# A change to a kernel

A Trainium2 kernel in Tile. Each change is traced through the code before it is run; then its result is given, and at the end why.

## The inputs

From the reference program:

~~~python
kernel_name = 'mk_conv_attn_hybrid_d2_conv_nchw128_033b0d'
~~~

The reference program's inputs, by name, type and shape:

~~~text
x: float32 [32, 128, 56, 56]
L0_conv_Alpha: float32 [128, 1, 1]
L0_conv_M: float32 [128, 128, 3, 3]
L0_conv_Z: float32 [5, 128, 128, 3, 3]
L0_conv_rv: float32 [1, 5]
L1_attn_Wq: float32 [128, 128]
L1_attn_bq: float32 [128]
L1_attn_Wk: float32 [128, 128]
L1_attn_bk: float32 [128]
L1_attn_Wv: float32 [128, 128]
L1_attn_bv: float32 [128]
L1_ffn_router_w: float32 [128, 8]
L1_ffn_router_b: float32 [8]
L1_ffn_expert_w: float32 [8, 128, 128]
L1_ffn_expert_b: float32 [8, 128]
~~~

## The kernel

This version passes the check below. Parts that the changes do not touch are left out, as marked.

~~~python
from contextlib import ExitStack
import concourse.bass as bass
import concourse.tile as tile
from concourse import mybir
from concourse.masks import make_identity
from concourse._compat import with_exitstack
F32 = mybir.dt.float32
BF16 = mybir.dt.bfloat16
I32 = mybir.dt.int32
U32 = mybir.dt.uint32
AF = mybir.ActivationFunctionType
ALU = mybir.AluOpType
AX = mybir.AxisListType
PSUM = bass.MemoryType.PSUM
DRAM = bass.MemoryType.DRAM
C = 128
GROUP = 4
TAPS = 9
K_REP = 5
N_EXP = 8
# ... lines 21 to 23 left out
GN_PARTS = 7
ROWS = 8
PER = 4
WIDE = PER * C
ROW = C + 4
N_PAIR = N_EXP * (N_EXP - 1) // 2
GROUPS = (8, 8, 8, 4)
DENSE = (8, 8, 12, 12)
IN_ORDER = {
    mybir.EngineType.PE,
    mybir.EngineType.DVE,
    mybir.EngineType.Activation,
    mybir.EngineType.Pool,
    mybir.EngineType.SP,
}
RUN, RANK = 0.20, 0.10
# ... lines 40 to 50 stand in the diff
CHAINS = 3.0
LAG = 0.12
# ... lines 53 to 59 stand in the diff
        self.due, self.key, self.engine, self.work = due, key, engine, work
        self.do, self.args, self.delay, self.slack, self.lag = do, args, delay, slack, lag
        self.after, self.take, self.free = after, take, free
        self.done = None
def in_order(steps):
    followers, missing = {}, {}
    takers, freeing = {r: [] for r in ROOM}, {}
    for s in steps.values():
        before = {k for k in s.after if k in steps}
# ... lines 69 to 72 left out
        for ring, k in s.free:
# ... lines 74 to 80 left out
    def start_of(s):
        t = max(s.ready, clock[s.engine])
        for ring in s.take:
# ... lines 84 to 89 left out
    def urgency(s):
        empties = EMPTIES if any(r in BANKS for r, _ in s.free) else 0.0
        return s.due - empties - (CHAINS if s.lag else 0.0)
    order = []
    while len(order) < len(steps):
        best = None
        for engine, pool in waiting.items():
# ... lines 97 to 99 left out
            first = min(t for t, _ in starts)
            if best is None or first < best[0]:
                best = first, starts
        assert best is not None, [(s.key, [(r, takers[r][-ROOM[r]]) for r in s.take]) for pool in waiting.values() for s in pool]
        first, starts = best
        t, s = min(
            ((t, s) for t, s in starts if t <= first + AHEAD[s.engine]),
# ... lines 107 to 110 left out
        s.done = t + s.work + s.delay
        for ring in s.take:
            takers[ring].append(s.key)
        order.append(s)
        for f in followers.get(s.key, []):
            missing[f.key] -= 1
            same = f.engine == s.engine and (not s.delay or f.key[0] == s.key[0])
# ... lines 118 to 124 left out
def conv_attn_moe_kernel(
    ctx: ExitStack,
    tc: tile.TileContext,
    x: bass.AP,
    alpha: bass.AP,
    m_w: bass.AP,
    z_w: bass.AP,
    rv: bass.AP,
    w_q: bass.AP,
    b_q: bass.AP,
    w_k: bass.AP,
    b_k: bass.AP,
    w_v: bass.AP,
    b_v: bass.AP,
    router_w: bass.AP,
    router_b: bass.AP,
    expert_w: bass.AP,
    expert_b: bass.AP,
    out: bass.AP,
):
    nc = tc.nc
    n_img, _, height, width = x.shape
    n_tok = height * width
    n_conv = height // ROWS
    n_ck = -(-n_tok // C)
    def rows_of(c):
        return min(C, n_tok - c * C)
    blocks = [list(range(c, min(n_ck, c + PER))) for c in range(0, n_ck, PER)]
    n_blk = len(blocks)
    def cols_of(b):
        return blocks[b][0] * C, min(n_tok, (blocks[b][-1] + 1) * C)
    most = n_ck - min(DENSE)
    group_of, last_of = {}, []
    for g, n in enumerate(GROUPS):
        for _ in range(n):
            group_of[len(group_of)] = g
        last_of.append(len(group_of) - 1)
    group_rows = [n * (n_tok - k * C) for n, k in zip(GROUPS, DENSE)]
    region = max(group_rows) + C
    zero_row = N_PAIR * region
    n_list = 2
    assert max(group_rows) // C + N_PAIR <= n_list * C
    const = ctx.enter_context(tc.tile_pool(name="const", bufs=1))
    spool = ctx.enter_context(tc.tile_pool(name="spool", bufs=2))
    bpool = ctx.enter_context(tc.tile_pool(name="bpool", bufs=3))
    dpool = ctx.enter_context(tc.tile_pool(name="dpool", bufs=2, space=DRAM))
    ps = ctx.enter_context(tc.tile_pool(name="ps", bufs=5, space=PSUM))
    ps_acc = ctx.enter_context(tc.tile_pool(name="ps_acc", bufs=1, space=PSUM))
    ps_ff = ctx.enter_context(tc.tile_pool(name="ps_ff", bufs=2, space=PSUM))
    ident = const.tile([C, C], F32, name="ident")
    make_identity(nc, ident)
    ones = const.tile([C, C], F32, name="ones")
    nc.vector.memset(ones, 1.0)
    ones_h = const.tile([C, C], BF16, name="ones_h")
    nc.vector.memset(ones_h, 1.0)
    one_i = const.tile([C, 1], I32, name="one_i")
# ... lines 181 to 189 stand in the diff
    group_w = const.tile([C, C // GROUP, GROUP], F32, name="group_w")
    nc.vector.tensor_scalar(
        group_w,
        member.unsqueeze(2).to_broadcast([C, C // GROUP, GROUP]),
        1.0 / (GROUP * n_tok),
        None,
        ALU.mult,
    )
    group_w = group_w.rearrange("p g k -> p (g k)")
    wq_sb = const.tile([C, C], F32, name="wq_sb")
# ... lines 200 to 206 stand in the diff
    rv_bc = const.tile([C, K_REP], F32, name="rv_bc")
    ew_d = const.tile([C, N_EXP * C], F32, name="ew_d")
    ew_s = const.tile([C, N_EXP * C], F32, name="ew_s")
    rw_sb = const.tile([C, N_EXP], F32, name="rw_sb")
    rb_bc = const.tile([C, N_EXP], F32, name="rb_bc")
    n_g = 9 * N_EXP
    eb9 = spool.tile([n_g, C], F32, tag="bq_kv", name="eb9")
    eb_row = bpool.tile([1, N_EXP * C], F32, tag="gated", bufs=2, name="eb_row")
# ... lines 215 to 217 left out
    def by_chunk(name, *shape):
        both = [const.tile([C, *shape], F32, name=f"{name}{j}") for j in range(2)]
# ... lines 220 to 222 left out
    st1_all = by_chunk("st1", n_ck, 6)
    st2_all = by_chunk("st2", n_ck, 6)
    gate_all = const.tile([C, 2 * (n_blk + n_blk % 2) * N_EXP * PER], F32, name="gate")
    nc.gpsimd.memset(gate_all, 0.0)
    move_all = [const.tile([C, N_Q], F32, name=f"move{j}") for j in range(2)]
    y_all = [const.tile([C, PER, C + 1], F32, name=f"y{j}") for j in range(3)]
# ... lines 229 to 232 left out
    tok_all = [const.tile([C, n_ck, C + N_EXP], F32, name=f"tok{j}") for j in range(HELD)]
# ... lines 234 to 242 left out
    nc.scalar.dma_start(rv_bc, rv.to_broadcast([C, K_REP]))
# ... lines 244 to 247 left out
    def load_small():
# ... lines 249 to 251 left out
        nc.gpsimd.dma_start(bq_col, b_q.unsqueeze(1))
        nc.gpsimd.dma_start(bq_bc, b_q.unsqueeze(0).to_broadcast([C, C]))
        nc.gpsimd.dma_start(bk_bc, b_k.unsqueeze(0).to_broadcast([C, C]))
        nc.gpsimd.dma_start(bv_bc, b_v.unsqueeze(0).to_broadcast([C, C]))
        nc.gpsimd.dma_start(rw_sb, router_w)
        nc.gpsimd.dma_start(rb_bc, router_b.unsqueeze(0).to_broadcast([C, N_EXP]))
        nc.gpsimd.dma_start(ew_s.rearrange("d (e c) -> d e c", c=C), expert_w.rearrange("e d c -> d e c"))
        nc.gpsimd.dma_start(eb_row, expert_b.rearrange("e c -> (e c)").unsqueeze(0))
# ... lines 260 to 262 left out
    def weight_sum(k, part):
        cols = slice(part * 3 * C, (part + 1) * 3 * C)
        nc.vector.scalar_tensor_tensor(
            w_acc[:, cols], z_sb[k][:, cols], rv_bc[:, k : k + 1], w_acc[:, cols], ALU.mult, ALU.add
# ... lines 267 to 278 left out
    def prepare():
        centre = spool.tile([C, C], F32, tag="prod", bufs=1, name="centre")
        nc.vector.tensor_scalar(centre, ident, -1.0 / C, None, ALU.add)
        inv_c = spool.tile([1, C], F32, tag="rem", bufs=1, name="inv_c")
        nc.vector.memset(inv_c, 1.0 / C)
        def centred(w, dst, bias=None):
            p = ps.tile([C, w.shape[1]], F32, tag="ps", name="centred")
# ... lines 286 to 291 left out
        for j in range(0, N_EXP * C, WIDE):
            half = slice(j, j + WIDE)
            centred(ew_s[:, half], ew_d[:, half])
            centred(ew_s[:, half], ew_s[:, half], eb_row[:, half])
        p = ps.tile([C, C], F32, tag="ps", name="wq_t_ps")
        nc.tensor.transpose(p, wq_sb, ident)
# ... lines 298 to 300 left out
        nc.vector.tensor_mul(wv_bk, wv_sb, bk_bc)
        nc.vector.scalar_tensor_tensor(
            n_bkbv, bk_bc, float(n_tok), bv_bc, ALU.mult, ALU.mult
        )
        for e in range(N_EXP):
            nc.gpsimd.memset(rank[:, e : e + 1], float(N_EXP - e))
        nc.vector.tensor_reduce(
            masks, ident[:n_g, :n_g].rearrange("p (j r) -> p j r", j=3), AX.X, ALU.add
        )
        part = bpool.tile([n_g, C], BF16, tag="gt", bufs=2, name="part")
        eb_sum = spool.tile([n_g, C], F32, tag="bq_kv", name="eb_sum")
        nc.vector.memset(eb_sum, 0.0)
        for j in range(3):
            nc.vector.tensor_copy(part, eb9)
            nc.vector.scalar_tensor_tensor(
                eb_sum, part, masks[:, j : j + 1], eb_sum, ALU.mult, ALU.add
            )
            if j < 2:
                nc.vector.tensor_sub(eb9, eb9, part)
        nc.vector.tensor_copy(eb_w, eb_sum)
    before = const.tile([C, C], BF16, name="before")
    upto = const.tile([N_PAIR, N_PAIR], F32, name="upto")
    pair_no = const.tile([C, N_PAIR], F32, name="pair_no")
    pair_row = const.tile([C, N_PAIR], F32, name="pair_row")
    pair_w = const.tile([C, 2, N_PAIR], F32, name="pair_w")
# ... lines 326 to 331 stand in the diff
    n_part = C // 4 + 1
    count_h = const.tile([n_part, N_PAIR], BF16, name="count_h")
    both = const.tile([n_part, C], BF16, name="both")
    hot_all = const.tile([C, most, N_PAIR], BF16, name="hot")
    run_all = const.tile([C, most + 1, N_PAIR], BF16, name="run")
    def prepare_sorted():
        nc.gpsimd.memset(run_all[:, 0], 0.0)
        nc.vector.memset(both, 0.0)
# ... lines 340 to 344 left out
        )
        nc.gpsimd.memset(upto, 1.0)
        nc.gpsimd.affine_select(
            upto, upto, [[1, N_PAIR]], ALU.is_ge, 0.0, base=0, channel_multiplier=-1
        )
        for u in range(1, N_EXP):
            for v in range(u):
                p = u * (u - 1) // 2 + v
# ... lines 353 to 365 stand in the diff
        )
    steps = {}
    def at(due, key, engine, work, do, *args, after=(), take=(), free=(), delay=0.0, slack=0.0):
        if isinstance(work, float):
            steps[key] = Step(due, key, engine, work, do, args, after, take, free, delay, slack, 0.0)
            return
        running = []
        def go_on():
            if not running:
                running.append(do(*args))
            next(running[0], None)
        lag = LAG if isinstance(work, list) else 0.0
        for j, w in enumerate(work):
            last = j == len(work) - 1
            part = key if last else (*key, "part", j)
            steps[part] = Step(
                due, part, engine, w, go_on, (), [(*key, "part", j - 1)] if j else after,
                [] if j else take, free if last else [], delay if last else 0.0, slack, lag,
            )
# ... lines 385 to 387 left out
    def var_of(stats, var, name):
        mean_e, m2_e = stats[:, :, 1], stats[:, :, 2]
        mean_o, m2_o = stats[:, :, 4], stats[:, :, 5]
        diff = spool.tile([C, n_ck], F32, tag=f"diff{name}", bufs=1, name="diff")
        nc.vector.tensor_sub(diff, mean_e, mean_o)
        nc.vector.scalar_tensor_tensor(var, m2_e, C * LN_EPS, m2_o, ALU.add, ALU.add)
        yield
        nc.vector.scalar_tensor_tensor(diff, diff, 0.25, diff, ALU.mult, ALU.mult)
        yield
        nc.vector.scalar_tensor_tensor(var, var, 1.0 / C, diff, ALU.mult, ALU.add)
    def rstd_of(var, dst, name):
        square = spool.tile([C, n_ck], F32, tag=f"square{name}", bufs=1, name="square")
        shape = [C, n_ck]
        nc.vector.tensor_tensor(
            square.bitcast(I32),
            var.bitcast(I32),
            one_i.to_broadcast(shape),
# ... lines 405 to 407 left out
        nc.vector.tensor_tensor(
            dst.bitcast(I32), guess.to_broadcast(shape), square.bitcast(I32), ALU.subtract
        )
        for _ in range(NEWTON):
# ... lines 412 to 414 left out
            nc.vector.scalar_tensor_tensor(square, square, -0.5, var, ALU.mult, ALU.mult)
            yield
            nc.vector.scalar_tensor_tensor(dst, square, 1.5, dst, ALU.add, ALU.mult)
    def sent_from(i, g):
        if i < 0:
            return []
        if i not in group_of or blocks[g][0] < DENSE[group_of[i]]:
            return [("tt_turn", i, g)]
        return [("scatter", i, c) for c in blocks[g]]
    def last_units(i):
        return (last_dense(i) + 1) * N_EXP // 2 - 1
    def last_dense(i):
        return DENSE[group_of[i]] // PER - 1 if i in group_of else n_blk - 1
    def plan_image(i: int):
# ... lines 429 to 432 left out
        n_dense = DENSE[group_of[i]] if i in group_of else n_ck
        n_sort = n_ck - n_dense
# ... lines 435 to 478 left out
        for k in range(n_load):
            at(
# ... lines 481 to 485 left out
                delay=7.0 if i == 1 else 13.0 if i < HELD else LOAD_LANDS,
            )
        for j in range(GN_PARTS):
            rows = j * height // GN_PARTS, (j + 1) * height // GN_PARTS
# ... lines 490 to 506 left out
            cv = ps.tile([C, ROWS, width], F32, tag="ps", name=f"cv_{i}_{b}")
# ... lines 508 to 529 left out
        def to_tokens(g):
            p = ps.tile([C, PER, C], F32, tag="ps", name=f"xt_{i}_{g}")
            cs = blocks[g]
# ... lines 533 to 536 left out
        def to_tokens_out(g):
            cs = blocks[g]
# ... lines 539 to 555 left out
        for b in range(n_conv):
            at(
# ... lines 558 to 560 left out
                take=["ps"],
# ... lines 562 to 566 left out
        for g in range(n_blk):
            b = min(n_conv - 1, (cols_of(g)[1] - 1) // (ROWS * width))
            due = s + 4 + 5.5 * b
            share = len(blocks[g]) / PER
            at(
                due, ("xt", i, g), "PE", 0.45 * share, to_tokens, g,
                after=[("conv_add", i, b), ("xt", i, g - 1)] + sent_from(i - HELD, g),
                take=["ps"],
# ... lines 575 to 657 left out
        def bias(g):
            cs = blocks[g]
# ... lines 660 to 663 left out
        for g in range(n_blk):
# ... lines 665 to 669 left out
            at(
                s + 52 + 3.3 * g, ("gram", i, g), "PE", 0.90 * share, gram, g,
                after=[("scaled", i, g), ("gram", i, g - 1), ("kv_7", i - 1)],
                take=[] if g else ["acc"], free=[("y", ("scaled", i, g))],
# ... lines 674 to 682 left out
        for j, (engine, work, do) in enumerate(kv_steps, 1):
# ... lines 684 to 688 left out
            at(
                s + 75 + j, (f"kv_{j}", i), engine, work, do, after=after,
                take=["acc"] if engine == "PE" else [],
                free=[] if engine == "PE" else [("acc", (f"kv_{j - 1}", i))],
# ... lines 693 to 701 left out
        def project(j):
            cs = q_groups[j]
            p = ps.tile([C, Q_GROUP, N_Q], F32, tag="ps", name=f"q_{i}_{j}")
# ... lines 705 to 726 left out
        def project_add(j):
            qs = d.pop(("qs", j))
            cs = q_groups[j]
# ... lines 730 to 735 left out
        for j, cs in enumerate(q_groups):
# ... lines 737 to 746 left out
            at(
# ... lines 748 to 752 left out
                free=[("qs", ("project_out", i, j))],
# ... lines 754 to 795 left out
        def route_3():
# ... lines 797 to 809 left out
        def dense_gates():
# ... lines 811 to 818 left out
            for lo, hi, per in ((0, full, PER), (full, n_db, n - full * PER)):
                if lo == hi:
                    continue
                cs = slice(lo * PER, min(n, hi * PER))
                first, second = (
# ... lines 824 to 835 left out
            p = ps.tile([C, n_half, C], F32, tag="ps", name=f"gt_ps_{i}")
# ... lines 837 to 839 left out
        def gate_out():
            p = d["gt_ps"]
            per_j = max(1, n_half // 2)
            rows = C // 2 if n_half == 1 else C
# ... lines 844 to 869 left out
        def parts_store():
            parts = d["parts"]
            gb = dpool.tile([n_db, 3, N_EXP, WIDE], BF16, tag="gb", name=f"gb_{i}")
            rows = N_EXP * PER
            n_part = parts.shape[0]
            for b in range(n_db):
                h, lo = b * rows // n_part, b * rows % n_part
# ... lines 877 to 920 left out
        def to_channels(b):
            d["tt", b] = bpool.tile([C, WIDE], F32, tag="tt", bufs=4, name=f"tt_{i}_{b}")
            p = ps.tile([C, WIDE], F32, tag="ps", name=f"l_{i}_{b}")
            lo, hi = cols_of(b)
# ... lines 925 to 930 left out
        def to_channels_out(b):
            lo, hi = cols_of(b)
            nc.scalar.copy(d["tt", b][:, : hi - lo], d.pop(("l", b))[:, : hi - lo])
        def spread(b, k):
            n = cols_of(b)[1] - cols_of(b)[0]
            if k == 0:
                gt = bpool.tile([n_g, WIDE], BF16, tag="gt", bufs=2, name=f"gt_{i}_{b}")
                rows = d["gb"][b, :, :, :n].rearrange("j e t -> (j e) t")
# ... lines 939 to 957 left out
        def experts(b, k):
            n = cols_of(b)[1] - cols_of(b)[0]
            if k == 0:
                d["ff", b] = ps_ff.tile([C, WIDE], F32, tag="ff", name=f"ff_{i}_{b}")
                nc.tensor.matmul(
                    d["ff", b][:, :n], lhsT=eb_w, rhs=d.pop(("gt", b))[:, :n], start=True, stop=False
                )
            g = d.pop(("gated", b, k))
# ... lines 966 to 974 left out
        def finish(b):
            lo, hi = cols_of(b)
            t = d["tt", b][:, : hi - lo]
            nc.vector.tensor_add(t, t, d.pop(("ff", b))[:, : hi - lo])
        def store(b):
            lo, hi = cols_of(b)
            t = d.pop(("tt", b))[:, : hi - lo]
            nc.sync.dma_start(out[i].rearrange("c h w -> c (h w)")[:, lo:hi], t)
# ... lines 983 to 986 left out
        for b in dense_blocks:
            share = (cols_of(b)[1] - cols_of(b)[0]) / WIDE
            n = b * pairs
            at(
                begin + n * unit - 4, ("tt_turn", i, b), "PE", 0.45 * share, to_channels, b,
                after=[("project_add", i, c // Q_GROUP) for c in blocks[b]]
                + [("gated", i, n - 2), ("gate_turn", i)]
                + [("tt_turn", i, b - 1) if b else ("tt_turn", i - 1, last_dense(i - 1))],
                take=["ps", "tt"],
            )
            at(
                begin + n * unit - 3, ("tt_out", i, b), "ACT", 0.47 * share, to_channels_out, b,
                after=[("tt_turn", i, b)], free=[("ps", ("tt_turn", i, b))],
            )
            for k in range(pairs):
                n = b * pairs + k
                at(
                    begin + n * unit - 12, ("spread", i, n), "SP", 0.43 + 1.3 * (k == 0), spread, b, k,
                    after=[("gate_store", i), ("spread", i, n - 1), ("spread", i - 1, last_unit)]
                    + ([("parts_store", i)] if k == 0 else []),
                    take=["bc"] if k else ["bc", "gt"], delay=SPREAD_LANDS,
                )
                at(
                    begin + n * unit, ("gated", i, n), "DVE", 1.14 * share, gated, b, k,
                    after=[("spread", i, n), ("tt_out", i, b)]
                    + [("gated", i, n - 1) if n else ("gated", i - 1, last_unit)],
                    take=["gated"], free=[("bc", ("spread", i, n))], slack=0.5,
                )
                at(
# ... lines 1016 to 1018 left out
                    take=[] if k else ["ff"],
                    free=[("gated", ("gated", i, n))] + ([] if k else [("gt", ("spread", i, n))]),
                )
            at(
                begin + n * unit + 4, ("finish", i, b), "DVE", 0.60 * share, finish, b,
                after=[("experts", i, n)],
                free=[("ff", ("experts", i, b * pairs))],
            )
            at(
                begin + n * unit + 5, ("store", i, b), "SP", 0.43, store, b,
                after=[("finish", i, b)], free=[("tt", ("tt_turn", i, b))], delay=STORE_LANDS,
            )
# ... lines 1031 to 1043 stand in the diff
            nc.vector.tensor_tensor(low, best1, best2, ALU.min)
            yield
            nc.vector.scalar_tensor_tensor(pair, high, -3.0, high, ALU.add, ALU.mult)
            yield
            nc.vector.scalar_tensor_tensor(pair, pair, 0.5, low, ALU.mult, ALU.add)
            d["pair"] = pair
            yield
            mark = spool.tile([C, n_sort], F32, tag="mark", bufs=1, name=f"mark_{i}")
            nc.vector.tensor_add(mark, pair, no_row[:, most - n_sort :])
            yield
            shape = [C, n_sort, N_PAIR]
            nc.vector.tensor_tensor(
                hot,
                mark.unsqueeze(2).to_broadcast(shape),
                pair_no.unsqueeze(1).to_broadcast(shape),
                ALU.is_equal,
            )
        def run_on():
            with nc.allow_low_precision(reason="numbers up to the chunks of an image"):
                for c in range(n_sort):
                    nc.gpsimd.tensor_tensor(run[:, c + 1], run[:, c], hot[:, c], ALU.add)
        def places():
            p = ps.tile([C, 2, N_PAIR], F32, tag="ps", name=f"places_{i}")
            if not first_of_group:
                nc.tensor.matmul(
                    p,
                    lhsT=both,
                    rhs=count_h.unsqueeze(1).to_broadcast([n_part, 2, N_PAIR]),
# ... lines 1072 to 1074 left out
            for j, lhs in enumerate((before, ones_h)):
                nc.tensor.matmul(
                    p[:, j], lhsT=lhs, rhs=run[:, n_sort], start=first_of_group, stop=first_of_group or j == 1
                )
            d["places"] = p
        def count_on():
            nc.scalar.copy(counts, d["places"])
            nc.scalar.copy(count_h, d.pop("places")[:n_part, 1])
        def count_rest():
            last = slice(n_part - 1, n_part)
            nc.vector.tensor_sub(count_h[last], count[last], count_h[last])
        def ranks():
            shape = [C, n_sort, N_PAIR]
            d["own"] = spool.tile(shape, F32, tag="own", bufs=1, name=f"own_{i}")
            nc.gpsimd.tensor_tensor(
                d["own"], run[:, :n_sort], counts[:, 0].unsqueeze(1).to_broadcast(shape), ALU.add
# ... lines 1091 to 1097 stand in the diff
            yield
            d["row_no"] = spool.tile([C, n_sort], U32, tag="row_no", bufs=4, name=f"row_no_{i}")
# ... lines 1100 to 1106 stand in the diff
                return spool.tile(shape, F32, tag=tag, bufs=1, name=f"{tag}_{i}")
            swap, move_by, g, h, mean = (tmp(t) for t in ("swap", "move_by", "g", "h", "mean"))
            gate1, gate2, r2 = (d[k][:, sort] for k in ("gate1", "gate2", "r2"))
            row = d["tok"][:, sort, :]
            d["a"] = a = spool.tile(shape, F32, tag="a", name=f"a_{i}")
            nc.vector.tensor_tensor(swap, d["best2"][:, sort], d["best1"][:, sort], ALU.is_gt)
            nc.vector.tensor_sub(move_by, gate2, gate1)
            nc.vector.tensor_mul(a, d["var2"][:, sort], r2)
            nc.vector.tensor_add(mean, st2[:, sort, 1], st2[:, sort, 4])
            yield
            nc.vector.tensor_mul(move_by, move_by, swap)
            nc.vector.scalar_tensor_tensor(a, mean, -0.5, a, ALU.mult, ALU.add)
            yield
# ... lines 1120 to 1131 stand in the diff
        def row_add(c):
            n = rows_of(c)
            t = d["tok"][:n, c, :C]
            nc.scalar.activation(
                t, t, AF.Identity, bias=d["a"][:n, c - n_dense : c - n_dense + 1]
            )
        def scatter(c):
            n = rows_of(c)
            nc.gpsimd.nop()
            dma = nc.gpsimd.indirect_dma_start(
                out=groups[group]["rows"],
                out_offset=bass.IndirectOffsetOnAxis(
                    ap=d["row_no"][:n, c - n_dense : c - n_dense + 1], axis=0
                ),
                in_=d["tok"][:n, c, :ROW],
                in_offset=None,
            )
            alone(f"rows{group}", dma, in_turn(dma))
# ... lines 1150 to 1156 stand in the diff
            after=[("pair_of", i), ("places", i - 1), ("ranks", i - 1)],
        )
        at(
            s + 133, ("places", i), "PE", 0.25, places,
            after=[("run_on", i), ("count_rest", i - 1), ("list_1", group - 1)], take=["ps"],
        )
        at(
            s + 134, ("count_on", i), "ACT", 0.35, count_on,
            after=[("places", i), ("ranks", i - 1), ("list_1", group - 1)],
            free=[("ps", ("places", i))],
        )
        at(s + 135, ("count_rest", i), "DVE", 0.08, count_rest, after=[("count_on", i)])
        at(
            s + 135, ("ranks", i), "POOL", RANK * n_sort, ranks,
            after=[("count_on", i), ("row_numbers", i - 1)],
        )
        at(
            s + 137, ("row_numbers", i), "DVE", [0.033 * n_sort, 0.034 * n_sort, 0.09], row_numbers,
            after=[("ranks", i), ("scatter", i - 2, n_ck - 1)],
        )
        at(
            s + 135, ("row_scalars", i), "DVE", [0.37, 0.19, 0.18, 0.31], row_scalars,
            after=[("route_5", i), ("row_add", i - 2, n_ck - 1)],
        )
        for k, c in enumerate(range(n_dense, n_ck)):
            at(
                s + 138 + 2 * k, ("row_add", i, c), "ACT", 0.30, row_add, c,
                after=[("row_scalars", i), ("row_numbers", i), ("project_add", i, c // Q_GROUP)],
# ... lines 1185 to 1191 stand in the diff
        if first_of_group:
            at(
                s + 100, ("open", group), "SP", 0.2, open_group, group,
# ... lines 1195 to 1239 stand in the diff
            lo, hi = cols_of(b)
            d["o", b] = bpool.tile([C, WIDE], F32, tag="o", bufs=2, name=f"o_{i}_{b}")
            nc.scalar.copy(d["o", b][:, : hi - lo], d.pop(("back_ps", b))[:, : hi - lo])
        def back_store(b):
            lo, hi = cols_of(b)
            nc.sync.dma_start(
                out[i].rearrange("c h w -> c (h w)")[:, lo:hi], d.pop(("o", b))[:, : hi - lo]
# ... lines 1247 to 1273 stand in the diff
                after=[("back_turn", i, b)], take=["o"], free=[("ps", ("back_turn", i, b))],
            )
            at(
                due + each * k / n_sort + 8, ("back_store", i, b), "SP", 0.43, back_store, b,
                after=[("back_out", i, b)], free=[("o", ("back_out", i, b))], delay=STORE_LANDS,
            )
    groups = {}
    def alone(key, dma, keep=()):
        tc.declare_no_dep(dma.ins, group=key, keep=list(keep), reason="writes rows of its own")
        tc.add_to_no_dep_group(key, dma.ins)
    in_turn_dep = mybir.DependencyInfo(mybir.DependencyClass.Sync, mybir.DependencyReason.DATA)
    moved = []
    def in_turn(dma):
        before = moved[-IN_FLIGHT:][:1] if len(moved) >= IN_FLIGHT else []
        for b in before:
            tc.add_manual_dep(dma.ins, b.name, in_turn_dep, reason="few under way")
        moved.append(dma.ins)
        return before
    def tiles_of(g):
        return (group_rows[g] + N_PAIR * (C - 1)) // C
    def parts_of(g):
        return -(-quads_of(g) * PER // C)
    def quads_of(g):
        return -(-tiles_of(g) // PER)
    def tiles_due(g):
        return base(last_of[g]) + 195, TILE_PACE[g] * P * GROUPS[g] / quads_of(g)
    def gather_due(g):
        begin, each = tiles_due(g)
        return begin + each * quads_of(g) + 15, GATHER_PACE[g] * P
    def open_group(g):
        rows = dpool.tile([zero_row + C, ROW], F32, tag="rows", name=f"rows_{g}")
        groups[g] = dict(rows=rows)
        alone(f"rows{g}", nc.sync.dma_start(rows[zero_row : zero_row + C, :], zeros))
    def list_1(g):
        d = groups[g]
        n_tiles = spool.tile([C, N_PAIR], F32, tag="n_tiles", bufs=1, name=f"n_tiles_{g}")
        ends = spool.tile([1, N_PAIR], F32, tag="ends", bufs=1, name=f"ends_{g}")
        d["ends"] = spool.tile([1, N_PAIR], I32, tag="ends_i", bufs=1, name=f"ends_i_{g}")
        diag = spool.tile([N_PAIR, N_PAIR], F32, tag="diag", bufs=1, name=f"diag_{g}")
        col = spool.tile([N_PAIR, 1], F32, tag="col", bufs=1, name=f"col_{g}")
        nc.vector.tensor_scalar(
            n_tiles, count, 1.0 / C, (C - 1.0) / (2 * C), ALU.mult, ALU.add
        )
        nc.vector.tensor_tensor(ends, count[:1], pair_row[:1], ALU.add)
        yield
        nc.vector.tensor_scalar(n_tiles, n_tiles, MAGIC, None, ALU.add)
        nc.vector.tensor_copy(d["ends"], ends)
        yield
        nc.vector.tensor_scalar(n_tiles, n_tiles, -MAGIC, None, ALU.add)
        yield
        nc.vector.tensor_mul(diag, n_tiles[:N_PAIR], ident[:N_PAIR, :N_PAIR])
        yield
        nc.vector.tensor_reduce(col, diag, AX.X, ALU.add)
        yield
        nc.vector.tensor_scalar(diag, upto, col, None, ALU.mult)
        d["n_tiles"], d["diag"] = n_tiles, diag
    def pad(g, p0, p1):
        d = groups[g]
        regs = [nc.sync.alloc_register(f"end_{g}_{p}") for p in range(p0, p1)]
        nc.sync.load(regs, d["ends"][:1, p0:p1])
        for r in regs:
            row = nc.sync.snap(r, min_val=0, max_val=zero_row - C)
            nc.sync.nop()
            alone(f"rows{g}", nc.sync.dma_start(d["rows"][bass.ds(row, C), :], zeros))
    def list_sum(g):
        d = groups[g]
        d["sum"] = ps.tile([C, N_PAIR], F32, tag="ps", name=f"ends_ps_{g}")
        nc.tensor.matmul(d["sum"], lhsT=ones[:N_PAIR], rhs=d["diag"], start=True, stop=True)
    def list_2(g):
# ... lines 1343 to 1349 left out
        d["shift"] = spool.tile([C, N_PAIR], F32, tag="shift", name=f"shift_{g}")
# ... lines 1351 to 1355 left out
        of, past, rows = ([tmp(f"{t}{h}") for h in halves] for t in ("of", "past", "rows_of"))
        first = [vals[:, h, 0:1] for h in halves]
# ... lines 1358 to 1363 left out
                rows[h], d["shift"], tile_row[:, h : h + 1], -float(zero_row), ALU.add, ALU.add
# ... lines 1365 to 1384 left out
    def list_3(g, h):
        d = groups[g]
        d["list_ps"] = ps.tile([3, C], F32, tag="ps", name=f"list_ps_{g}_{h}")
        nc.tensor.matmul(d["list_ps"], lhsT=d["vals"][:, h], rhs=ident, start=True, stop=True)
    def list_4(g, h):
        d = groups[g]
        most_listed = max(quads_of(k) for k in range(len(GROUPS))) * PER
# ... lines 1392 to 1394 left out
        nc.vector.tensor_copy(part, d["list_ps"][:, : part.shape[1]])
    def registers(engine, g, kind, q, max_val):
        regs = [engine.alloc_register(f"r{kind}_{g}_{q}_{k}") for k in range(PER)]
        engine.load(regs, groups[g]["list"][kind : kind + 1, q * PER : (q + 1) * PER])
        return [engine.snap(r, min_val=0, max_val=max_val) for r in regs]
    def tile_load(g, q):
        d = groups[g]
        t = bpool.tile([C, PER, ROW], F32, tag="t_in", name=f"t_in_{g}_{q}")
        for k, row in enumerate(registers(nc.sync, g, 0, q, zero_row)):
            nc.sync.dma_start(t[:, k, :], d["rows"][bass.ds(row, C), :])
        d["in", q] = t
    def tile_turn(g, q):
        d = groups[g]
        p = ps.tile([C, WIDE], F32, tag="ps", name=f"turn_{g}_{q}")
        for k in range(PER):
            nc.tensor.transpose(p[:, k * C : (k + 1) * C], d["in", q][:, k, :C], ident)
        d["turn", q] = p
    def tile_turned(g, q):
        d = groups[g]
        t = bpool.tile([C, WIDE], F32, tag="turned", bufs=2, name=f"turned_{g}_{q}")
        nc.scalar.copy(t, d.pop(("turn", q)))
        d["turned", q] = t
    def tile_experts(g, q, h):
        d = groups[g]
        t = d["turned", q]
        if h == 0:
            d["cols", q] = [registers(nc.tensor, g, 1 + j, q, (N_EXP - 1) * C) for j in range(2)]
        p = ps.tile([C, 2, 2, C], F32, tag="ps", name=f"to_{g}_{q}_{h}")
        for k in range(2):
            n = 2 * h + k
            for j in range(2):
                nc.tensor.matmul(
                    p[:, k, j, :],
                    lhsT=t[:, n * C : (n + 1) * C],
                    rhs=ew_s[:, bass.ds(d["cols", q][j][n], C)],
# ... lines 1430 to 1433 left out
    def tile_read(g, q, h):
        d = groups[g]
        if h == 0:
            d["v", q] = bpool.tile([C, PER, C], F32, tag="v", name=f"v_{g}_{q}")
            d["w", q] = bpool.tile([C, PER, C], F32, tag="w", bufs=2, name=f"w_{g}_{q}")
        p = d.pop(("to", q, h))
        for k in range(2):
            n = 2 * h + k
            row = d["in", q][:, n, :]
            nc.scalar.activation(
# ... lines 1444 to 1446 left out
                bias=row[:, C + 2 : C + 3],
                scale=row[:, C : C + 1],
            )
            nc.scalar.mul(d["w", q][:, n, :], p[:, k, 1, :], row[:, C + 1 : C + 2])
    def tile_sum(g, q):
        d = groups[g]
        v = d["v", q]
        nc.vector.tensor_add(v, v, d.pop(("w", q)))
# ... lines 1455 to 1468 stand in the diff
        at(
            s + 140, ("list_1", g), "DVE", [0.2, 0.2, 0.1, 0.1, 0.1, 0.1], list_1, g,
            after=[("count_on", last), ("list_3", g - 1, parts_of(g - 1) - 1), ("pad", g - 1, 6)],
        )
        at(s + 141, ("list_sum", g), "PE", 0.2, list_sum, g, after=[("list_1", g)], take=["ps"])
        at(
            s + 142, ("list_2", g), "DVE",
            [0.1, 0.1] + [w * parts_of(g) for w in (0.25, 0.1, 0.2, 0.2, 0.18, 0.1)], list_2, g,
            after=[("list_sum", g)], free=[("ps", ("list_sum", g))],
        )
        for h in range(parts_of(g)):
            at(
                s + 143 + h, ("list_3", g, h), "PE", 0.25, list_3, g, h,
                after=[("list_2", g), ("list_4", g, h - 1)], take=["ps"],
            )
            at(
                s + 143.5 + h, ("list_4", g, h), "DVE", 0.25, list_4, g, h,
                after=[("list_3", g, h)] + ([("tile_experts", g - 2, quads_of(g - 2) - 1, 0)] if g > 1 else []),
                free=[("ps", ("list_3", g, h))],
            )
        for j in range(7):
            at(
                s + 143 + 3 * j, ("pad", g, j), "SP", 2.6, pad, g, 4 * j, 4 * j + 4,
                after=[("list_1", g), ("open", g), ("pad", g, j - 1)], delay=3.0,
            )
        begin, each = tiles_due(g)
        members = [i for i in group_of if group_of[i] == g]
        for q in range(quads_of(g)):
            due = begin + each * q
            at(
                due - 12, ("tile_load", g, q), "SP", 2.7, tile_load, g, q,
                after=[("list_4", g, parts_of(g) - 1), ("pad", g, 6)]
                + [("tile_load", g, q - 1) if q else ("tile_load", g - 1, quads_of(g - 1) - 1)]
                + [("scatter", i, c) for i in members for c in range(DENSE[g], n_ck)],
                take=["t_in"], delay=TILE_LANDS,
            )
            at(
                due, ("tile_turn", g, q), "PE", 0.45, tile_turn, g, q,
                after=[("tile_load", g, q), ("tile_turn", g, q - 1), ("tile_experts", g, q - 2, 1)],
                take=["ps"],
            )
            at(
                due + 1, ("tile_turned", g, q), "ACT", 0.47, tile_turned, g, q,
                after=[("tile_turn", g, q)], take=["turned"], free=[("ps", ("tile_turn", g, q))], slack=1.0,
            )
            for h in range(2):
                at(
                    due + 2 + 2 * h, ("tile_experts", g, q, h), "PE", 0.90, tile_experts, g, q, h,
                    after=[("tile_turned", g, q), ("tile_experts", g, q, h - 1)], take=["ps"],
                    free=[("turned", ("tile_turned", g, q))] if h else [],
                )
                at(
                    due + 3 + 2 * h, ("tile_read", g, q, h), "ACT", 1.20, tile_read, g, q, h,
                    after=[("tile_experts", g, q, h), ("tile_read", g, q, h - 1)],
                    take=[] if h else ["v", "w"], free=[("ps", ("tile_experts", g, q, h))], slack=2.0,
                )
            at(
                due + 9, ("tile_sum", g, q), "DVE", 0.60, tile_sum, g, q,
                after=[("tile_read", g, q, 1)], free=[("w", ("tile_read", g, q, 0))],
            )
            at(
                due + 10, ("tile_out", g, q), "DVE", 0.61, tile_out, g, q,
# ... lines 1531 to 1542 stand in the diff
        plan_group(g)
    for k in range(K_REP):
        at(0.0, ("weights", k), "SP", 0.01, lambda: None, delay=9.5 + 2.2 * k)
        for part in range(3):
            at(
                float(k), ("weight_sum", k, part), "DVE", 0.5, weight_sum, k, part,
                after=[("weights", k), ("weight_sum", k - 1, part)],
            )
    for part in range(3):
# ... lines 1552 to 1555 left out
    at(5.0, ("small",), "POOL", 20.0, load_small, delay=3.0)
# ... lines 1557 to 1559 left out
    with tc.manual_schedule(engines=IN_ORDER):
# ... lines 1561 to 1579 left out
def kernel(**inputs):
# ... lines 1581 to 1584 left out
    o, ci, kh, kw = host["L0_conv_M"].shape
# ... lines 1586 to 1589 left out
    for name in _INS:
        a = _np.ascontiguousarray(host[name])
        arrays[f"in_{name}_dram"] = a
        args.append(
            nc.dram_tensor(
                f"in_{name}_dram", a.shape, mybir.dt.from_np(a.dtype), kind="ExternalInput"
            ).ap()
        )
    args.append(nc.dram_tensor("out_0_dram", host["x"].shape, F32, kind="ExternalOutput").ap())
# ... lines 1599 to 1602 left out
~~~

## The check

Each version is built for the chip and then run in the instruction-level simulator with its race detector on. The run must end, and the outputs must be finite and agree with the reference within bounds. A version can fail by a data race, a semaphore race, a deadlock, NaN or inf, wrong values, a read of memory that it has not written, or a refusal by the build. The simulator fills memory that was never written with NaN and refuses most reads of bytes that still belong to an earlier tile. Tile gives a tile its slot at its first write; tiles of one tag take their slots in the order in which the code first writes them, while other ready work may be reordered; a deadlock over slots is found when the kernel is built.

## Change 1, to the kernel above

~~~diff
--- before.py
+++ after.py
@@ -40,11 +40,13 @@
 NEWTON = 3
 IN_FLIGHT = 4
 HELD, LOADS, LOAD_LANDS = 3, 4, 10.0
-GATE_LANDS, SPREAD_LANDS, STORE_LANDS, TILE_LANDS, GATHER_LANDS = 5.0, 6.5, 5.0, 6.0, 12.0
+GATE_LANDS, SPREAD_LANDS, STORE_LANDS, TILE_LANDS, FETCH_LANDS = 5.0, 6.5, 5.0, 6.0, 8.0
 TILE_PACE = (0.7, 0.6, 0.4, 0.3)
 GATHER_PACE = (1.0, 0.8, 0.5, 0.4)
 N_Q = C + 2 * N_EXP
 Q_GROUP = 3
+BACK = 3
+SEND = 1.4
 P = 60.0
 HOP = dict(PE=0.8, DVE=0.5, ACT=0.5, POOL=0.5, SP=0.5)
 AHEAD = dict(PE=0.3, DVE=0.05, ACT=0.3, POOL=0.3, SP=0.3)
@@ -53,7 +55,7 @@
 BANKS, EMPTIES = ("ps", "acc", "ff"), 7.0
 ROOM = dict(
     ps=5, acc=1, ff=2, y=3, qs=3, tt=4, bc=4, gt=2, gated=2,
-    t_in=3, turned=2, v=3, w=2, back=12, sent=4, o=2,
+    t_in=3, turned=2, v=3, w=2, back=BACK, sent=4, o=2,
 )
 class Step:
     def __init__(self, due, key, engine, work, do, args, after, take, free, delay, slack, lag):
@@ -181,9 +183,7 @@
     nc.vector.memset(one_i, 1)
     guess = const.tile([C, 1], I32, name="guess")
     nc.vector.memset(guess, 0x5F3759DF)
-    m_one = const.tile([C, 2], F32, name="m_one")
-    nc.vector.memset(m_one, -1.0)
-    member = bpool.tile([C, C // GROUP], F32, tag="back", bufs=14, name="member")
+    member = bpool.tile([C, C // GROUP], F32, tag="back", bufs=BACK, name="member")
     nc.vector.tensor_reduce(
         member, ident.rearrange("p (g k) -> p g k", k=GROUP), AX.X, ALU.add
     )
@@ -200,7 +200,7 @@
     wk_sb = const.tile([C, C], F32, name="wk_sb")
     wv_sb = const.tile([C, C], F32, name="wv_sb")
     bq_bc = const.tile([C, C], F32, name="bq_bc")
-    bk_bc = bpool.tile([C, C], F32, tag="back", bufs=14, name="bk_bc")
+    bk_bc = bpool.tile([C, C], F32, tag="back", bufs=BACK, name="bk_bc")
     bv_bc = const.tile([C, C], F32, name="bv_bc")
     bq_col = const.tile([C, 1], F32, name="bq_col")
     alpha_col = const.tile([C, 1], F32, name="alpha_col")
@@ -326,6 +326,7 @@
     tile_no = const.tile([C, n_list], F32, name="tile_no")
     tile_row = const.tile([C, n_list], F32, name="tile_row")
     no_row = const.tile([C, most], F32, name="no_row")
+    token_no = const.tile([C, most], F32, name="token_no")
     zeros = const.tile([C, ROW], F32, name="zeros")
     counts = const.tile([C, 2, N_PAIR], F32, name="counts")
     count = counts[:, 1]
@@ -353,13 +354,18 @@
                 nc.gpsimd.memset(pair_no[:, p : p + 1], float(p))
                 nc.gpsimd.memset(pair_w[:, 0, p : p + 1], float((N_EXP - 1 - u) * C))
                 nc.gpsimd.memset(pair_w[:, 1, p : p + 1], float((N_EXP - 1 - v) * C))
-        nc.gpsimd.memset(zeros, 0.0)
+        nc.vector.memset(zeros, 0.0)
         nc.vector.tensor_scalar(pair_row, pair_no, float(region), None, ALU.mult)
         p = ps.tile([C, 1], F32, tag="ps", name="tile_no_ps")
         nc.tensor.matmul(p, lhsT=before, rhs=ones_h[:, :1], start=True, stop=True)
         for h in range(n_list):
             nc.vector.tensor_scalar(tile_no[:, h : h + 1], p, float(h * C), None, ALU.add)
         nc.vector.tensor_scalar(tile_row, tile_no, float(C), None, ALU.mult)
+        for k in range(most):
+            nc.vector.tensor_scalar(
+                token_no[:, k : k + 1], tile_no[:, :1], float((k + 1) * C), None, ALU.add
+            )
+        nc.vector.tensor_copy(zeros[:, C + 3 : ROW], tile_no[:, :1])
         nc.vector.memset(no_row, 0.0)
         nc.vector.tensor_scalar(
             no_row[:, most - 1 :], tile_no[:, :1], float(rows_of(n_ck - 1)), 100.0, ALU.is_ge, ALU.mult
@@ -1031,13 +1037,14 @@
         if i not in group_of:
             return
         group = group_of[i]
+        member_no = i - (last_of[group] - GROUPS[group] + 1)
         first_of_group = i == 0 or group_of[i - 1] != group
         sort = slice(n_dense, n_ck)
         hot, run = hot_all[:, :n_sort], run_all[:, : n_sort + 1]
         def pair_of():
             high, low, pair = (
                 spool.tile([C, n_sort], F32, tag=t, bufs=n, name=f"{t}_{i}")
-                for t, n in (("high", 1), ("low", 1), ("pair", 13))
+                for t, n in (("high", 1), ("low", 1), ("pair", 2))
             )
             best1, best2 = d["best1"][:, sort], d["best2"][:, sort]
             nc.vector.tensor_tensor(high, best1, best2, ALU.max)
@@ -1091,7 +1098,7 @@
             )
         def row_numbers():
             own = d.pop("own")
-            place = spool.tile([C, n_sort], F32, tag="place", bufs=13, name=f"place_{i}")
+            place = spool.tile([C, n_sort], F32, tag="place", bufs=1, name=f"place_{i}")
             nc.vector.tensor_tensor(own, hot, own, ALU.mult)
             yield
             nc.vector.tensor_reduce(place, own, AX.X, ALU.add)
@@ -1100,7 +1107,6 @@
             nc.vector.scalar_tensor_tensor(
                 d["row_no"], d["pair"], float(region), place, ALU.mult, ALU.add
             )
-            d["place"] = place
         def row_scalars():
             shape = [C, n_sort]
             def tmp(tag):
@@ -1120,12 +1126,9 @@
             nc.vector.tensor_add(g, gate1, move_by)
             nc.vector.tensor_sub(h, gate2, move_by)
             yield
-            pair_shape = [C, n_sort, 2]
-            nc.vector.tensor_tensor(
-                row[:, :, C + 2 : ROW],
-                a.unsqueeze(2).to_broadcast(pair_shape),
-                m_one.unsqueeze(1).to_broadcast(pair_shape),
-                ALU.mult,
+            nc.vector.tensor_scalar(row[:, :, C + 2], a, -1.0, None, ALU.mult)
+            nc.vector.tensor_scalar(
+                row[:, :, C + 3], token_no[:, :n_sort], float(member_no * n_sort * C), None, ALU.add
             )
             nc.vector.tensor_mul(row[:, :, C], g, r2)
             nc.vector.tensor_mul(row[:, :, C + 1], h, r2)
@@ -1150,7 +1153,7 @@
         at(
             s + 132, ("pair_of", i), "DVE",
             [0.17, 0.09, 0.09, 0.09, 0.034 * n_sort], pair_of,
-            after=[("route_3", i), ("row_numbers", i - 1), ("places", i - 1), ("result_rows", i - 13)],
+            after=[("route_3", i), ("row_numbers", i - 1), ("places", i - 1)],
         )
         at(
             s + 132.5, ("run_on", i), "POOL", RUN * n_sort, run_on,
@@ -1185,7 +1188,7 @@
                 take=["sent"],
             )
             at(
-                s + 140 + 2 * k, ("scatter", i, c), "POOL", 1.5, scatter, c,
+                s + 140 + 2 * k, ("scatter", i, c), "POOL", SEND, scatter, c,
                 after=[("row_add", i, c), ("row_numbers", i), ("open", group)],
                 free=[("sent", ("row_add", i, c))], delay=3.0,
             )
@@ -1195,45 +1198,22 @@
                 after=[("prepare_sorted",), ("rstd1", i)]
                 + ([("tile_load", group - 2, quads_of(group - 2) - 1)] if group > 1 else []),
             )
-        def result_rows():
-            shape = [C, n_sort, N_PAIR]
-            own = spool.tile(shape, F32, tag="own2", bufs=1, name=f"own2_{i}")
-            by = spool.tile([C, n_sort], F32, tag="by", bufs=1, name=f"by_{i}")
-            nc.vector.tensor_tensor(
-                own,
-                d["pair"].unsqueeze(2).to_broadcast(shape),
-                pair_no.unsqueeze(1).to_broadcast(shape),
-                ALU.is_equal,
-            )
-            yield
-            shift = groups[group]["shift"].unsqueeze(1).to_broadcast(shape)
-            nc.vector.tensor_tensor(own, own, shift, ALU.mult)
-            yield
-            nc.vector.tensor_reduce(by, own, AX.X, ALU.add)
-            yield
-            d["res_no"] = spool.tile([C, n_sort], U32, tag="res_no", bufs=4, name=f"res_no_{i}")
-            nc.vector.scalar_tensor_tensor(by, d["pair"], float(region), by, ALU.mult, ALU.subtract)
-            yield
-            nc.vector.tensor_add(d["res_no"], by, d["place"])
-        def gather(c):
-            d["back", c] = bpool.tile([C, C], F32, tag="back", bufs=14, name=f"back_{i}_{c}")
-            n = rows_of(c)
-            dma = nc.gpsimd.indirect_dma_start(
-                out=d["back", c][:n, :],
-                out_offset=None,
-                in_=groups[group]["res"][: quads_of(group) * WIDE, :],
-                in_offset=bass.IndirectOffsetOnAxis(
-                    ap=d["res_no"][:n, c - n_dense : c - n_dense + 1], axis=0
-                ),
-            )
-            in_turn(dma)
+        def fetch(b):
+            n, cs = rows_of(blocks[b][0]), blocks[b]
+            d["back", b] = bpool.tile([C, PER, C], F32, tag="back", bufs=BACK, name=f"back_{i}_{b}")
+            first = (1 + member_no * n_sort + cs[0] - n_dense) * C
+            rows = groups[group]["res"][first : first + len(cs) * C, :]
+            nc.sync.dma_start(
+                d["back", b][:n, : len(cs), :], rows.rearrange("(k p) c -> p k c", p=C)[:n]
+            )
         def back_turn(b):
             lo, hi = cols_of(b)
             p = ps.tile([C, WIDE], F32, tag="ps", name=f"back_ps_{i}_{b}")
-            for c in blocks[b]:
+            t = d.pop(("back", b))
+            for k, c in enumerate(blocks[b]):
                 n = rows_of(c)
                 nc.tensor.transpose(
-                    p[:, c * C - lo : c * C - lo + n], d.pop(("back", c))[:n, :], ident[:n, :n]
+                    p[:, k * C : k * C + n], t[:n, k, :], ident[:n, :n]
                 )
             d["back_ps", b] = p
         def back_out(b):
@@ -1247,27 +1227,19 @@
             )
         begin, each = gather_due(group)
         due = begin + each * (i - last_of[group] + GROUPS[group] - 1)
-        at(
-            due - 8, ("result_rows", i), "DVE", [0.034 * n_sort] * 3 + [0.09] * 2, result_rows,
-            after=[("list_2", group), ("gather", i - 3, n_ck - 1), ("result_rows", i - 1)],
-            delay=3.0,
-        )
         k = 0
         for b in range(n_dense // PER, n_blk):
             share = len(blocks[b]) / PER
-            for c in blocks[b]:
-                at(
-                    due + each * k / n_sort, ("gather", i, c), "POOL", 1.5, gather, c,
-                    after=[("result_rows", i)]
-                    + [("gather", i, c - 1) if k else ("gather", i - 1, n_ck - 1)]
-                    + [("tile_store", group, q) for q in range(quads_of(group))],
-                    take=["back"], delay=GATHER_LANDS,
-                )
-                k += 1
+            at(
+                due + each * k / n_sort, ("fetch", i, b), "SP", 0.43, fetch, b,
+                after=[("send", group, q, k) for q in range(quads_of(group)) for k in range(PER)]
+                + [("fetch", i, b - 1) if k else ("fetch", i - 1, n_blk - 1)],
+                take=["back"], delay=FETCH_LANDS,
+            )
+            k += len(blocks[b])
             at(
                 due + each * k / n_sort + 5, ("back_turn", i, b), "PE", 0.45 * share, back_turn, b,
-                after=[("gather", i, c) for c in blocks[b]], take=["ps"],
-                free=[("back", ("gather", i, c)) for c in blocks[b]],
+                after=[("fetch", i, b)], take=["ps"], free=[("back", ("fetch", i, b))],
             )
             at(
                 due + each * k / n_sort + 6, ("back_out", i, b), "ACT", 0.47 * share, back_out, b,
@@ -1455,14 +1427,22 @@
     def tile_out(g, q):
         d = groups[g]
         v = d["v", q]
+        d["no", q] = bpool.tile([C, PER], U32, tag="no", bufs=4, name=f"no_{g}_{q}")
+        nc.vector.tensor_copy(d["no", q], d["in", q][:, :, C + 3])
         nc.vector.tensor_add(v, v, d.pop(("in", q))[:, :, :C])
-    def tile_store(g, q):
+    def send(g, q, k):
         d = groups[g]
-        v = d.pop(("v", q))
-        if q == 0:
-            d["res"] = dpool.tile([n_list * C * C, C], F32, tag="res", name=f"res_{g}")
-        rows = d["res"][q * WIDE : (q + 1) * WIDE, :].rearrange("(k p) c -> p k c", p=C)
-        nc.sync.dma_start(rows, v)
+        if q == 0 and k == 0:
+            rows = GROUPS[g] * (n_ck - DENSE[g]) * C + C
+            d["res"] = dpool.tile([rows, C], F32, tag="res", name=f"res_{g}")
+        nc.gpsimd.nop()
+        dma = nc.gpsimd.indirect_dma_start(
+            out=d["res"],
+            out_offset=bass.IndirectOffsetOnAxis(ap=d["no", q][:, k : k + 1], axis=0),
+            in_=d["v", q][:, k, :],
+            in_offset=None,
+        )
+        alone(f"res{g}", dma, in_turn(dma))
     def plan_group(g):
         last = last_of[g]
         s = base(last)
@@ -1531,12 +1511,13 @@
                 after=[("tile_sum", g, q), ("tile_out", g, q - 1)],
                 free=[("t_in", ("tile_load", g, q))],
             )
-            at(
-                due + 12, ("tile_store", g, q), "SP", 0.43, tile_store, g, q,
-                after=[("tile_out", g, q), ("tile_store", g, q - 1)]
-                + ([("gather", last_of[g - 2], n_ck - 1)] if q == 0 and g > 1 else []),
-                free=[("v", ("tile_read", g, q, 0))], delay=STORE_LANDS,
-            )
+            for k in range(PER):
+                at(
+                    due + 12 + k, ("send", g, q, k), "POOL", SEND, send, g, q, k,
+                    after=[("tile_out", g, q), ("send", g, q, k - 1) if k else ("send", g, q - 1, PER - 1)]
+                    + ([("fetch", last_of[g - 2], n_blk - 1)] if q == k == 0 and g > 1 else []),
+                    free=[("v", ("tile_read", g, q, 0))] if k == PER - 1 else [], delay=3.0,
+                )
     for i in range(n_img):
         plan_image(i)
     for g in range(len(GROUPS)):
~~~

### Trace

1. Hunks in order.
- Constants: `FETCH_LANDS` replaces `GATHER_LANDS`; `BACK = 3`, `SEND = 1.4`; `ROOM` back 12 → 3.
- `m_one` removed; `member` and `bk_bc` (tag "back") bufs 14 → 3.
- New const `token_no` [128, most].
- `zeros` memset moves from Pool to DVE; `token_no` filled; `zeros[:, C+3]` gets `tile_no[:, :1]`.
- `member_no` added; tag "pair" 13 → 2; "place" 13 → 1; `d["place"]` dropped.
- `row_scalars`: column C+2 = -a, column C+3 = token number.
- `pair_of` loses `result_rows`; scatter cost becomes `SEND`.
- `result_rows` and `gather` removed; `fetch` (SP DMA, [C, PER, C] tile of tag "back") added; `back_turn` reads the one tile.
- `tile_out` makes U32 `no` (tag "no", bufs 4); `tile_store` becomes `send`, four indirect scatters per quad into DRAM `res`, in no-dep group `res{g}`.

2. Sizes. `height` and `width` come from `x.shape`: 56 and 56. `last_units`, `most` and `group_rows` fit 56×56: n_tok 3136, n_ck 25, last chunk 64 rows, n_blk 7 with blocks[6] = [24], most 17. The assertion holds: group_rows[0] = 8·(3136−1024) = 16896, and 132+28 = 160 ≤ 256. n_sort is 17, 17, 13, 13.

3. Token numbers. `tile_no[:, 0]` is p + 0, where p comes from `before` times ones. `no_row` compares it with `rows_of(n_ck-1)`, so it is the partition number. `token_no[p,k] = p + (k+1)·128`. Column C+3 = p + (k+1+member_no·n_sort)·128.
- Group 0, member 0, k=0: rows 128..255.
- Member 7, k=16: (17+119)·128 = 17408, plus p ≤ 63 for scattered rows.
- `res` has 8·17·128+128 = 17536 rows, so this is in bounds.
- Group 3: 4·13·128+128 = 6784; the largest base is (13+39)·128 = 6656.
All values are exact in fp32, and the copy to U32 is of whole numbers. `row_no` is already written as U32 by DVE; `no` is a 4-byte SBUF output.

4. Fetch indices. `first = (1 + member_no*n_sort + cs[0] - n_dense)*C` equals the base for k = cs[0]−n_dense. `(k p) c -> p k c` puts row first+k·128+p at [p,k].
- Image 0, b=2: cs 8..11, rows 128..639, n=128.
- b=6: cs [24], n=64, rows 17·128.. +63 only, through `[:n]`.
`n = rows_of(blocks[b][0])` serves the whole block only if a partial chunk stands alone, which holds for [24]. Rows 64..127 of that chunk are never written and never read. `back_turn` reads `t[:n, k, :]`, exactly the fetched part. `k*C` equals the old `c*C - lo`.

5. Does every token row get written once? Each token is scattered once into `rows`. Each listed tile is loaded at `ds(row, C)`, 128 rows from its pair's region.
- Rows past the pair's count come from `pad`, which writes `zeros` at `ends` = count + pair_row for 128 rows.
- Pad row j has column C+3 = j, in 0..127, the dump area below row 128.
- Unused tiles load `zero_row`, also `zeros`, with indices 0..127.
Inside one DMA the pad rows are consecutive j and the tokens are distinct, so no index repeats. The Trainium skill, DMA: Bandwidth & Descriptors, requires unique indices within one scatter, and that is met.

6. Do different DMAs write the same bytes? Yes. A partial tile of pair p writes res rows 0, 1, ... and the next pair's partial tile writes the same rows. Every unused tile writes all of 0..127. Group 0 lists (16896+28·127)//128 = 159 tiles, 160 with quads, against about 132+ used, so many sends hit the dump area.
- `alone` declares `declare_no_dep` with the reason "writes rows of its own", which is not true for the dump rows.
- The only ordering left is `in_turn`: DMA m waits for m−4. Sends k=0..3 of one trailing quad all write rows 0..127 with no wait between them.
- The same skill page says DMAs on one queue are not ordered in their writes.
This is a real unordered write-after-write. The data are zeros, since g = h = 0 and bias 0, and nobody reads them.

7. Is there a comparable overlap already? `pad` writes [end, end+128) of each pair, past all scattered rows, and region = max rows + C keeps the pads disjoint from each other. So the old `alone` group really had disjoint writes, and the new one does not. Whether the detector takes the declared group as waiving the check, or tracks indirect destinations by actual rows, is not printed. The Trainium skill does not say. The old scatters name the whole `rows` tensor as output and run four at a time, so the declaration or the actual rows is what lets them pass.

8. Readers of `res`. `fetch` is placed after all `send` steps, is not in the no-dep group, and so gets its dependencies from Tile. In the `after` list the comprehension's `k` is local and shadows nothing outside, so `if k` uses the chunk counter. `send(g,0,0)` follows `("fetch", last_of[g-2], n_blk-1)`, and the fetch chain orders all earlier ones.

9. Tag "back": ROOM 3, bufs 3; before it was 12 against 14. `member` is read once for `group_w` in setup. `bk_bc` is read in `prepare` for `wv_bk` and `n_bkbv`; any later use lies in lines left out. Fetches start long after setup, so three slots are free. Space: 3·2048 B = 6 KiB against 14·512 = 7 KiB. The smaller tags offset `token_no` (68 B) and `no`.

10. Tag "pair", bufs 2: the last reader is now `row_numbers` i, and `pair_of` i follows `row_numbers` i−1, which is enough. Tag "place", bufs 1, is written and read inside one `row_numbers`, and these are chained through `ranks`.

11. Tag "no", bufs 4, with no ROOM ring. `tile_out` q needs v of q. v has room 3 and is freed at send(q', 3), so at most three `no` tiles are live. Across groups `tile_load` is chained and v counts the same way. No cycle forms. `d["in", q]` is read before the pop in the next line.

12. `zeros` is now written twice on DVE, and Tile orders those writes. `open_group` follows `prepare_sorted`. `row_scalars` gains one DVE op within the same yields: three yields, four parts, as before. Column C+3 is written for all 128 partitions before the scatter reads `:ROW`. In `send` the `nop` followed by an indirect DMA has the form of `scatter`, with contiguous `v[:, k, :]` as source. Removed waits (`result_rows`, the gather chain) were on steps that are gone.

13. Weighing. Indices, bounds, slots and values close. The one open point is step 6, overlapping zero writes to res rows 0..127 by sends in flight together. `alone(f"res{g}", dma, in_turn(dma))` declares these independent, and the rows are never fetched because `first` ≥ 128. The forecast is a pass if the declaration covers the overlap; otherwise a DRAM data race there is the first failure.

Verdict before the run: it passes the check (chance of passing: 60 in 100).

### Result

The version failed with a data race.

~~~text
RaceCondition: Single-core race (core 0)
WRITE(res_0_7205) without proper synchronization with prior op WRITE(res_0_7205) that updates DMASW5_49 to 432, but this WRITE only waited on DMASW5_49 >= 416. Both are SDMA packets (numbered per (queue, engine) ring, over the whole run, in the order their producers registered them): prior is packet #213 on SWDGE queue 0 (qPoolDynamic) engine 6; current is packet #216 on SWDGE queue 0 (qPoolDynamic) engine 11: different SDMA engines of one queue, and nothing but a waited semaphore orders packets across engines. Remedy: wait the earlier DMA's semaphore before issuing the later one, or keep ever [cut]
Prior Instruction I-8720 :  PL DMACopy wait:S[DMASW1_49]>=432 out=[dt.float32@res_0_7205_set:[[128, 17536], [1, 128]]] in=[dt.float32@v_0_8_8253_set:[[512, 128], [1, 128]], dt.uint32@no_0_8_8457_set:[[4, 128], [1, 1]], R[Pool_last_index_8718]] queue=qPoolDynamic mode=Copy oob_is_err=True cce_op=AluOpType.bypass single_packet=False ant_dge_precooked=False  update:S[DMASW5_49]+=16
Current Instruction I-8789 :  PL DMACopy wait:S[DMASW4_49]>=432 out=[dt.float32@res_0_7205_set:[[128, 17536], [1, 128]]] in=[dt.float32@v_0_8_8253_set+256:[[512, 128], [1, 128]], dt.uint32@no_0_8_8457_set+2:[[4, 128], [1, 1]], R[Pool_last_index_8787]] queue=qPoolDynamic mode=Copy oob_is_err=True cce_op=AluOpType.bypass single_packet=False ant_dge_precooked=False  update:S[DMASW0_49]+=16
~~~

## Trying a fix

Step 6 found it: I-8720 and I-8789, sends k=0 and k=2 of quad 8, overlap in `res_0_7205` dump rows. I-8789's `in_turn` wait is `DMASW4_49`, not `DMASW5_49` at 432. `alone` hides the overlap; Tile must order sends. Message cut after "keep ever".

~~~diff
--- before.py
+++ after.py
@@ -1443,5 +1443,5 @@
             in_offset=None,
         )
-        alone(f"res{g}", dma, in_turn(dma))
+        in_turn(dma)
     def plan_group(g):
         last = last_of[g]
~~~

Without the no-dep declaration, Tile sees each `send` overwrite `res` and makes it wait for the earlier one, so repeated writes to dump rows 0..127 are ordered; `fetch` still follows the last send. No tile or byte is added. The removed `gather` also used plain `in_turn`. The risk is a second fault, in `fetch` or a reused slot, that the race hid, since the run stopped inside group 0. The longer waits on Pool follow queue order, so no cycle is expected. Chance of passing: 80 in 100.

The patched version passed the check.

The pass confirms that the sends no longer race in the simulator; it was not run on a chip. The patch cures the fault for the check, with more order than needed: token rows are disjoint, yet every `send` now waits for the one before, giving up the overlap that `in_turn` allowed. Separate discard rows per tile, set where `tile_out` makes `no`, might keep it under `alone`.

## Why change 1 failed

The deciding rule is in the message and in the Trainium skill, DMA: Bandwidth & Descriptors: only a waited semaphore orders DMAs across engines. Before the change, `tile_store` wrote its own `WIDE` rows of `res` for each quad with no `alone`, and `scatter` and `pad` pass under `alone` because their rows are disjoint.

By the code a chip would be unharmed (not run): `fetch` starts at row 128 or above and never reads the raced rows.

On a chip. Only the checker objects to this; by the code and the pages no harm to the result on a chip follows (not run).

The trace in hindsight. Step 6 found the cause: "This is a real unordered write-after-write." Step 13 then forecast "a pass if the declaration covers the overlap", leaning, at 60 in 100, on a waiver in the simulator that step 7 had said is not printed.

The printed code pointed the other way. The call is made on `tc` with the reason "writes rows of its own": a promise that lets Tile drop waits, which step 6 had already shown false. The detector runs on the built kernel. Step 7 showed that the old group's writes were really disjoint, so their passing gave no support for a waiver. An unordered overlap that the trace had proved should have outranked an unprinted exemption.

The pair in the message is from quad 8 of 40, which fits the partial-tile case of step 6. This is inferred: the message names no rows, and part of `list_2`, which lists the tiles, is left out.

To carry over. When a DMA is put into a no-dependency group, check the rows that each member writes against those that the members in flight with it write or read, padding and discard rows included. Where no other wait orders two members, writes to a shared discard row are unordered even if they hold zeros and are never read, because the declaration only removes waits.
